# A change to a kernel

A Trainium2 kernel in Tile for eight cores. Each change is traced through the code before it is run; then its result is given, and at the end why.

## The inputs

From the reference program:

~~~python
kernel_name = 'mk_vit_tower_d1_tok_img768_r4_e442e7'
~~~

The reference program's inputs, by name, type and shape, before any split over the cores:

~~~text
x: bfloat16 [64, 3, 224, 224]
L0_tok_W: bfloat16 [192, 768]
L0_tok_b: bfloat16 [192]
L0_attn_qkv_w: bfloat16 [576, 192]
L0_attn_qkv_b: bfloat16 [576]
L0_attn_ln_g: bfloat16 [192]
L0_attn_ln_b: bfloat16 [192]
L0_ffn_W1: bfloat16 [8, 768, 192]
L0_ffn_b1: bfloat16 [8, 768]
L0_ffn_W2: bfloat16 [8, 192, 768]
L0_ffn_b2: bfloat16 [8, 192]
L0_ffn_Wr1: bfloat16 [192, 192]
L0_ffn_br1: bfloat16 [192]
L0_ffn_Wr2: bfloat16 [8, 192]
L0_ffn_br2: bfloat16 [8]
~~~

## The kernel

This version passes the check below.

~~~python
import contextlib
import itertools
import concourse.bass as bass
from concourse import mybir
from concourse.masks import make_identity
from concourse.replica_groups import get_cc_xor_peer_info
BF = mybir.dt.bfloat16
F32 = mybir.dt.float32
I32 = mybir.dt.int32
U32 = mybir.dt.uint32
ACTF = mybir.ActivationFunctionType
ALU = mybir.AluOpType
AX = mybir.AxisListType
CORES = ("core_a", "core_b", "hbm")
RG = [list(range(8))]
NB = 8
NT = 196
H2 = 98
D = 192
NE = 8
CAP = NB // 2 * NT
UNIT = 256
NU = 14
ROW = 196
NF = 11
EPS = 1e-5
BIG = float(1 << 20)
def input_shard_spec():
    return {
        "x": (CORES, None, None, None),
        "L0_ffn_W1": (CORES, None, None),
        "L0_ffn_b1": (CORES, None),
        "L0_ffn_W2": (CORES, None, None),
    }
def kernel(tc, ins, outs):
    nc = tc.nc
    V, S, G, T = nc.vector, nc.scalar, nc.gpsimd, nc.tensor
    out = outs[0]
    st = contextlib.ExitStack()
    with tc.sbuf_pool(name="const", bufs=1) as cp, \
         st:
        ps2 = st.enter_context(tc.psum_pool(name="ps2", bufs=2))
        ps1 = st.enter_context(tc.psum_pool(name="ps1", bufs=3))
        psa = st.enter_context(tc.psum_pool(name="psa", bufs=1))
        ap = st.enter_context(tc.sbuf_pool(name="attn", bufs=1))
        wp = st.enter_context(tc.sbuf_pool(name="work", bufs=2))
        def P2(dt=F32):
            return ps2.tile([128, 2, 512 if dt == F32 else 1024], dt, name="p2" + ("f" if dt == F32 else "b"), tag="p2")
        def P1(dt=F32):
            return ps1.tile([128, 512 if dt == F32 else 1024], dt, name="p1" + ("f" if dt == F32 else "b"), tag="p1")
        flip = [0]
        def evac(dst, src):
            flip[0] ^= 1
            if flip[0]:
                S.copy(dst, src)
            else:
                V.tensor_copy(dst, src)
        xv = ins["x"].rearrange("b c (hp ph) w -> (b c hp) (ph w)", ph=16)
        xt = [wp.tile([84, 16 * 224], BF, name=f"x{i}", tag="x", bufs=3) for i in range(4)]
        def bc(ap1d, p, n):
            return ap1d.rearrange("(o n) -> o n", o=1).broadcast_to([p, n])
        def row(nm):
            return ins[nm].rearrange("(o n) -> o n", o=1)
        S.preload_act_table_set("natural_log_exp_and_others")
        wt_raw = ap.tile([96, 2, 768], BF, name="wt_raw", tag="s2")
        nc.scalar.dma_start(wt_raw[:], ins["L0_tok_W"].rearrange("(a p) f -> p a f", p=96))
        for hh in range(2):
            nc.sync.dma_start(xt[0][:, hh * 1792:(hh + 1) * 1792], xv[0:84, hh * 1792:(hh + 1) * 1792])
        qkv_raw = ap.tile([96, 6, 192], BF, name="qkv_raw", tag="s3")
        nc.scalar.dma_start(qkv_raw[:], ins["L0_attn_qkv_w"].rearrange("(a p) f -> p a f", p=96))
        tokb = ap.tile([H2, 192], BF, name="tokb")
        nc.sync.dma_start(tokb[:], bc(ins["L0_tok_b"], H2, 192))
        rows = cp.tile([8, 256], BF, name="rows")
        V.memset(rows[:], 0.0)
        qbr = cp.tile([3, 2, 64], BF, name="qbr")
        nc.sync.dma_start(qbr[:], ins["L0_attn_qkv_b"][0:384].rearrange("(s m f) -> m s f", s=2, m=3))
        nc.sync.dma_start(rows[0:1, 0:192], row("L0_attn_ln_g"))
        nc.sync.dma_start(rows[1:2, 0:192], row("L0_attn_ln_b"))
        nc.sync.dma_start(xt[1][:], xv[84:168, :])
        nc.sync.dma_start(rows[2:3, 0:192], row("L0_ffn_br1"))
        bvb = ap.tile([H2, 192], BF, name="bvb")
        nc.sync.dma_start(bvb[:], bc(ins["L0_attn_qkv_b"][384:576], H2, 192))
        w1_raw = ap.tile([128, 6, 192], BF, name="w1_raw")
        nc.sync.dma_start(w1_raw[:], ins["L0_ffn_W1"].rearrange("e (a p) d -> p (e a) d", p=128))
        nc.sync.dma_start(xt[2][:], xv[168:252, :])
        w2_raw = ap.tile([96, 2, 768], BF, name="w2_raw", tag="s2")
        nc.sync.dma_start(w2_raw[:], ins["L0_ffn_W2"].rearrange("e (a p) f -> p (e a) f", p=96))
        wr1_raw = ap.tile([96, 2, 192], BF, name="wr1_raw")
        nc.sync.dma_start(wr1_raw[:], ins["L0_ffn_Wr1"].rearrange("(a p) d -> p a d", p=96))
        wr2_raw = ap.tile([8, 192], BF, name="wr2_raw")
        nc.sync.dma_start(wr2_raw[:], ins["L0_ffn_Wr2"][:, :])
        br2b = cp.tile([H2, 8], BF, name="br2b")
        nc.sync.dma_start(br2b[:], bc(ins["L0_ffn_br2"], H2, 8))
        nc.sync.dma_start(xt[3][:], xv[252:336, :])
        ident = cp.tile([128, 128], BF, name="ident")
        make_identity(nc, ident[:])
        epsb = {}
        for nm, val in (("a", EPS * EPS), ("b", EPS)):
            t = cp.tile([128, 1], F32, name="eps" + nm)
            V.memset(t[:], val)
            epsb[nm] = t
        onesf = cp.tile([128, 128], BF, name="onesf")
        V.memset(onesf[:], 1.0)
        runs = []
        for i in range(2):
            t = cp.tile([128, 8], F32, name=f"run{i}")
            V.memset(t[:], 0.0)
            runs.append(t)
        PTW = 2 * 392 + 32
        pts = []
        for i in range(4):
            t = ap.tile([H2, PTW], BF, name=f"pt{i}")
            V.memset(t[:, 784:PTW], 0.0)
            pts.append(t)
        tts, vas, bufn = [], [], [0]
        for i in range(3):
            t = ap.tile([128, 2, 2, 198], BF, name=f"tt{i}")
            V.memset(t[:, :, :, 0:198:197], 0.0)
            tts.append(t)
            t = ap.tile([H2, 2, 2, 12, 17], BF, name=f"va{i}")
            V.memset(t[:, :, :, :, 16:17], 1.0)
            vas.append(t)
        wqk = ap.tile([128, 3, 2, 384], BF, name="wqk")
        V.memset(wqk[:], 0.0)
        wvv = ap.tile([128, 2, 192], BF, name="wvv")
        V.memset(wvv[:], 0.0)
        h0 = cp.tile([H2, 16, 192], F32, name="h0")
        h = cp.tile([H2, 16, 192], F32, name="h")
        recs = cp.tile([H2, 8, 24], F32, name="recs")
        yb = cp.tile([H2, 16, 2, ROW], BF, name="yb")
        xs = [nc.dram_tensor(f"xs_rows{i}", [6656, ROW], BF) for i in range(2)]
        yt = [nc.dram_tensor(f"yt_rows{i}", [2 * CAP, D], BF) for i in range(2)]
        w1a = cp.tile([97, 8, 1536], BF, name="w1a")
        w2a = cp.tile([128, 8, 1152], BF, name="w2a")
        b2z = cp.tile([128, 8, 192], BF, name="b2z")
        ones1 = cp.tile([128, 128], BF, name="ones1")
        ltri = cp.tile([H2, H2], BF, name="ltri")
        iota8 = cp.tile([H2, 8], F32, name="iota8")
        iotau = cp.tile([128, NU], F32, name="iotau")
        iotas = cp.tile([128, 2], F32, name="iotas")
        iotak = cp.tile([128, 4], F32, name="iotak")
        ebase = cp.tile([128, 8], F32, name="ebase")
        xus = [cp.tile([97, 2, UNIT], BF, name=f"xu{i}") for i in range(4)]
        def late_constants():
            G.iota(iota8[:], [[1, 8]], base=0, channel_multiplier=0, allow_small_or_imprecise_dtypes=True)
            G.iota(ebase[:], [[CAP, 8]], base=0, channel_multiplier=0, allow_small_or_imprecise_dtypes=True)
            G.affine_select(out=ltri[:], in_=onesf[0:H2, 0:H2], pattern=[[1, H2]], compare_op=ALU.is_gt, fill=0.0,
                            base=0, channel_multiplier=-1)
            for hf in range(2):
                G.iota(yb[:, 8 * hf:8 * hf + 8].bitcast(I32)[:, :, :, 96:97].rearrange("p a b o -> p a (b o)"), [[2 * H2, 8], [1, 2]], base=0, channel_multiplier=2)
            G.memset(yb[:, :, :, 195:196], 0.0)
            zt = cp.tile([128, 4 * ROW], BF, name="zt")
            V.memset(zt[:], 0.0)
            for hf in range(2):
                nc.sync.dma_start(xs[hf][:, :].rearrange("(p a b) f -> p a (b f)", p=128, b=4), zt[:].unsqueeze(1).broadcast_to([128, 13, 4 * ROW]))
            yield
            G.iota(iotau[:], [[1, NU]], base=0, channel_multiplier=0, allow_small_or_imprecise_dtypes=True)
            G.iota(iotas[:], [[128, 2]], base=0, channel_multiplier=1, allow_small_or_imprecise_dtypes=True)
            G.iota(iotak[:], [[UNIT, 4]], base=0, channel_multiplier=0, allow_small_or_imprecise_dtypes=True)
            V.memset(b2z[:], 0.0)
            nc.sync.dma_start(b2z[0:1, :, :], ins["L0_ffn_b2"].rearrange("(o e) d -> o e d", o=1))
            G.memset(ones1[:], 0.0)
            G.memset(ones1[0:1, :], 1.0)
            for t in xus:
                G.memset(t[96:97, :, :], 1.0)
            yield
        SYNC = mybir.DependencyInfo(mybir.DependencyClass.Sync, mybir.DependencyReason.DATA)
        scat = {}
        def scatter(key, **kw):
            i = G.indirect_dma_start(in_offset=None, **kw)
            for j in scat.setdefault(key, []):
                tc.declare_no_dep(i.ins, j.ins, reason="disjoint rows")
            scat[key].append(i)
        def after_scatters(key, inst):
            for j in scat[key]:
                tc.add_manual_dep(inst.ins, j.ins.name, SYNC, reason="rows of every scatter")
        tokw = ap.tile([128, 3, 2, 192], BF, name="tokw")
        wt_re = ap.tile([96, 2, 3, 2, 128], BF, name="wt_re", tag="s1")
        for a in range(2):
            for t3 in range(3):
                src = wt_raw[:, a, t3 * 256:(t3 + 1) * 256].rearrange("p (pw q) -> p q pw", pw=16)
                dst = wt_re[:, a, t3].rearrange("p hf (ph pw) -> p (hf ph) pw", pw=16)
                (S.copy if a else V.tensor_copy)(dst, src)
        for t3 in range(3):
            p = P1(BF)
            for hf in range(2):
                for a in range(2):
                    T.transpose(p[:, (hf * 2 + a) * 96:(hf * 2 + a + 1) * 96], wt_re[:, a, t3, hf, :], ident[0:96, 0:96])
            evac(tokw[:, t3].rearrange("p a b -> p (a b)"), p[:, 0:384])
        cols = cp.tile([128, 2, 8], F32, name="cols")
        brc = cp.tile([96, 2, 8], F32, name="brc")
        qkb = cp.tile([128, 2, 2, 3], F32, name="qkb")
        def prepare_qkv():
            V.tensor_copy(rows[:, 192:256], rows[:, 128:192])
            p = P1(BF)
            for c in range(2):
                T.transpose(p[:, c * 8:c * 8 + 8], rows[:, c * 128:(c + 1) * 128], ident[0:8, 0:8])
                T.transpose(p[0:96, 16 + c * 8:24 + c * 8], rows[:, c * 96:(c + 1) * 96], ident[0:8, 0:8])
            V.tensor_copy(cols[:].rearrange("p a b -> p (a b)"), p[:, 0:16])
            V.tensor_copy(brc[:].rearrange("p a b -> p (a b)"), p[0:96, 16:32])
            dup = wp.tile([96, 6, 128], BF, name="dup", bufs=1)
            V.tensor_copy(dup[:].rearrange("p a (r j) -> p a r j", r=2),
                          qkv_raw[:, :, 128:192].unsqueeze(2).broadcast_to([96, 6, 2, 64]))
            for blk in range(6):
                p = P1(BF)
                T.transpose(p[:, 0:96], qkv_raw[:, blk, 0:128], ident[0:96, 0:96])
                T.transpose(p[:, 96:192], dup[:, blk, :], ident[0:96, 0:96])
                if blk < 4:
                    s, hb = blk // 2, (blk % 2) * 6
                    dst = wqk[:, :, s, :].rearrange("p k (h r j) -> p k h r j", h=12, r=2)[:, :, hb:hb + 6]
                    src = p[:, 0:192].rearrange("p (c h j) -> p c h j", c=2, h=6)
                    sa, sb = (0.3, -0.05) if s == 0 else (1.0, 1.0)
                    S.mul(dst[:, 0, :, 0, :], src[:, 0], sa)
                    V.tensor_scalar_mul(dst[:, 2, :, 1, :], src[:, 0], sb)
                    S.mul(dst[0:64, 1, :, 0, :], src[0:64, 1], sa)
                    V.tensor_scalar_mul(dst[64:128, 1, :, 1, :], src[64:128, 1], sb)
                else:
                    V.tensor_copy(wvv[:, 0, (blk - 4) * 96:(blk - 3) * 96], p[:, 0:96])
                    V.tensor_copy(wvv[0:64, 1, (blk - 4) * 96:(blk - 3) * 96], p[0:64, 96:192])
            for s in range(2):
                t = cp.tile([3, 2, 4, 2, 16], BF, name=f"qbs{s}")
                src = qbr[:, s, :].rearrange("m (h j) -> m h j", h=4)
                sa, sb = (0.3, -0.05) if s == 0 else (1.0, 1.0)
                V.tensor_scalar_mul(t[:, 0, :, 0, :], src, sa)
                V.tensor_scalar_mul(t[:, 0, :, 1, :], src, 3.0 * sb)
                V.memset(t[:, 1, :, 0, :], 0.0)
                V.tensor_scalar_mul(t[:, 1, :, 1, :], src, -sb)
                p = P1(BF)
                for r in range(2):
                    T.transpose(p[:, r * 4:r * 4 + 3], t[:, r].rearrange("p a b c -> p (a b c)"), ident[0:3, 0:3])
                V.tensor_copy(qkb[:, s], p[:, 0:8].rearrange("p (a b) -> p a b", a=2)[:, :, 0:3])
        def prepare_late():
            pass
        wr1 = cp.tile([96, 2, 192], BF, name="wr1")
        wr2 = cp.tile([96, 2, 8], BF, name="wr2")
        def experts():
            w1m = ap.tile([97, 2, 768], BF, name="w1m", tag="s1")
            w2m = ap.tile([128, 6, 192], BF, name="w2m", tag="s3")
            V.memset(w1m[96:97, 1, :], 0.0)
            nc.sync.dma_start(w1m[96:97, 0, :], ins["L0_ffn_b1"][:, :])
            for dc in range(2):
                p = P1(BF)
                for a in range(6):
                    T.transpose(p[0:96, a * 128:(a + 1) * 128], w1_raw[:, a, dc * 96:(dc + 1) * 96], ident[:])
                S.copy(w1m[0:96, dc], p[0:96, 0:768])
                yield
            for q in range(2):
                p = P1(BF)
                for f in range(3):
                    for a in range(2):
                        fc = q * 3 + f
                        T.transpose(p[:, f * 192 + a * 96:f * 192 + (a + 1) * 96], w2_raw[:, a, fc * 128:(fc + 1) * 128], ident[0:96, 0:96])
                V.tensor_copy(w2m[:, q * 3:(q + 1) * 3].rearrange("p f d -> p (f d)"), p[:, 0:576])
                yield
            p = P1(BF)
            for dc in range(2):
                for a in range(2):
                    T.transpose(p[0:96, (dc * 2 + a) * 96:(dc * 2 + a + 1) * 96], wr1_raw[:, a, dc * 96:(dc + 1) * 96], ident[0:96, 0:96])
            V.tensor_copy(wr1[:].rearrange("p a b -> p (a b)"), p[0:96, 0:384])
            p = P1(BF)
            for dc in range(2):
                T.transpose(p[0:96, dc * 8:dc * 8 + 8], wr2_raw[:, dc * 96:(dc + 1) * 96], ident[0:8, 0:8])
            V.tensor_copy(wr2[:].rearrange("p a b -> p (a b)"), p[0:96, 0:16])
            yield
            gather["ctx"] = tc.collective(replica_groups=RG, shared_outs=[w1a[:], w2a[:]], sems=1)
            cc = gather["cc"] = gather["ctx"].__enter__()
            gather["n"] = cc.remote_dma_broadcast_einops(w1a[:], w1m[:].rearrange("p a b -> p (a b)"), remote_sem=cc.sems[0], repeat="R p f -> S p R f")
            gather["n"] += cc.remote_dma_broadcast_einops(w2a[:], w2m[:].rearrange("p a b -> p (a b)"), remote_sem=cc.sems[0], repeat="R p f -> S p R f")
            yield
        def experts_wait():
            cc = gather["cc"]
            cc.wait_inc(cc.sems[0], gather["n"], acquire=[w1a[:], w2a[:]])
            gather["ctx"].__exit__(None, None, None)
            yield
        gather = {}
        def rstd_of(mv, n, scale, bias, nm):
            r = wp.tile([H2, n], F32, name="rs" + nm)
            S.activation(r[:], mv[:, :, 1], ACTF.Ln, bias=epsb[nm][0:H2, :], scale=scale)
            S.activation(r[:], r[:], ACTF.Exp, scale=-0.5)
            return r
        ptn = [0]
        def stage_tok(pr):
            xT = wp.tile([128, 2, 2, 588], BF, name="xT", bufs=1)
            xr = wp.tile([84, 14, 2, 128], BF, name="xr", bufs=1)
            for hf in range(2):
                sx = xt[pr][:, hf * 1792:(hf + 1) * 1792].rearrange("p (ph wp pw) -> p wp ph pw", ph=8, wp=14)
                dx = xr[:, :, hf, :].rearrange("p wp (ph pw) -> p wp ph pw", pw=16)
                for b in range(2):
                    (G if pr else V).tensor_copy(dx[:, 7 * b:7 * b + 7], sx[:, 7 * b:7 * b + 7])
            yield
            for hf in range(2):
                dst = xT[:, hf].rearrange("p i (r b w) -> p b (i r) w", b=2, w=7)
                for b in range(2):
                    p = P1(BF)
                    for w in range(7):
                        T.transpose(p[:, w * 84:(w + 1) * 84], xr[:, b * 7 + w, hf, :], ident[0:84, 0:84])
                    (V.tensor_copy if b and hf else S.copy)(dst[:, b], p[:, 0:588].rearrange("p (w r) -> p r w", w=7))
                    yield
            for im in range(2):
                p = P1()
                pv = p[0:H2, 0:384].rearrange("p (c e) -> p c e", c=2)
                for c in range(2):
                    for k in range(6):
                        hf, t3 = k // 3, k % 3
                        lhsT = xT[:, hf, im, :].rearrange("p (n c t) -> p c t n", t=3, c=2)[:, c, t3, :]
                        T.matmul(pv[:, c], lhsT=lhsT, rhs=tokw[:, t3, hf, :], start=(k == 0), stop=(k == 5))
                    if c == 0:
                        yield
                ci = (2 * pr + im) * 2
                V.tensor_add(h0[:, ci:ci + 2, :], pv, tokb[:].unsqueeze(1).broadcast_to([H2, 2, 192]))
                yield
        def ln_stats(x, ci, n):
            st = wp.tile([H2, n, 6], F32, name="st")
            mv = wp.tile([H2, n, 2], F32, name="mv")
            for c in range(n):
                V.bn_stats(st[:, c, :], x[:, ci + c, :])
                V.bn_aggr(mv[:, c, :], st[:, c, :])
            return mv
        def stage_qkv(pr, res, i0=0, ni=2):
            ci, n = pr * 4 + 2 * i0, 2 * ni
            mv = ln_stats(h0, ci, n)
            rs = rstd_of(mv, n, 1.0 + EPS, EPS * EPS, "a")
            yield
            z = wp.tile([H2, n, 256], BF, name="z", bufs=1)
            nb = wp.tile([H2, n], F32, name="nb")
            V.tensor_scalar_mul(nb[:], mv[:, :, 0], -1.0)
            V.tensor_tensor(nb[:], nb[:], rs[:], ALU.mult)
            for c in range(n):
                S.activation(z[:, c, 0:192], h0[:, ci + c, :], ACTF.Identity, bias=nb[:, c:c + 1], scale=rs[:, c:c + 1])
                V.tensor_copy(z[:, c, 192:256], z[:, c, 128:192])
            slot = bufn[0] % 3
            bufn[0] += 1
            tt = tts[slot][:, :, 0:ni]
            yield
            p = P1(BF)
            pv = p[:, 0:392 * ni].rearrange("p (k i c n) -> p k i c n", k=2, i=ni, c=2)
            for c in range(n):
                for k in range(2):
                    T.transpose(pv[:, k, c // 2, c % 2, :], z[:, c, k * 128:(k + 1) * 128], ident[0:H2, 0:H2])
            tv = tt[:, :, :, 1:197].rearrange("p k i (n c) -> p k i c n", c=2)
            S.activation(tv[:, 0], pv[:, 0], ACTF.Identity, bias=cols[:, 0, 1:2], scale=cols[:, 0, 0:1])
            V.tensor_scalar(tv[:, 1], pv[:, 1], cols[:, 1, 0:1], cols[:, 1, 1:2], ALU.mult, ALU.add)
            yield
            va = vas[slot]
            for im in range(ni):
                p = P1()
                pv = p[0:H2, 0:384].rearrange("p (c e) -> p c e", c=2)
                for c in range(2):
                    for k in range(2):
                        T.matmul(pv[:, c], lhsT=tt[:, k, im, 1 + c:197:2] if c == 0 else tt[:, k, im, 2:198:2], rhs=wvv[:, k, :], start=(k == 0), stop=(k == 1))
                V.tensor_tensor(va[:, im, :, :, 0:16], pv.rearrange("p c (h j) -> p c h j", h=12),
                                bvb[:].rearrange("p (h j) -> p h j", h=12).unsqueeze(1).broadcast_to([H2, 2, 12, 16]), ALU.add)
                yield
            sh = wp.tile([128, 2, ni, 196], BF, name="sh", bufs=1)
            bx = wp.tile([128, ni, 196], BF, name="bx")
            V.tensor_tensor(sh[:], tt[:, :, :, 0:196], tt[:, :, :, 2:198], ALU.add)
            V.tensor_tensor(tt[64:128, 1, :, 1:197], sh[64:128, 1], tt[64:128, 1, :, 1:197], ALU.add)
            V.tensor_tensor(bx[:], sh[:, 0], tt[:, 0, :, 1:197], ALU.add)
            yield
            qk = wp.tile([128, 2, 3, ni, 196], BF, name="qk")
            for m in range(3):
                for s in range(2):
                    p = P1()
                    mv3 = (tt[:, 0, :, 1:197], tt[:, 1, :, 1:197], bx[:])
                    for k in range(3):
                        T.matmul(p[:, 0:196 * ni].rearrange("p (i n) -> p i n", i=ni), lhsT=wqk[:, k, s, m * 128:(m + 1) * 128], rhs=mv3[k], start=(k == 0), stop=(k == 2))
                    dv = qk[:, s, m].rearrange("p i (c n) -> p i c n", c=2)
                    sv = p[:, 0:196 * ni].rearrange("p (i n c) -> p i c n", i=ni, c=2)
                    if s == 0:
                        S.activation(dv, sv, ACTF.Identity, bias=qkb[:, s, 0, m:m + 1])
                    else:
                        V.tensor_scalar_add(dv, sv, qkb[:, s, 0, m:m + 1])
                    if s == 0:
                        yield
                e = qk[:, :, m, :, 0:196:195]
                V.tensor_tensor(e, e, qkb[:, :, 1, m:m + 1].unsqueeze(3).broadcast_to([128, 2, ni, 2]), ALU.add)
                yield
            for i in range(ni):
                res[(pr, i0 + i)] = (qk[:, 0, :, i, :], qk[:, 1, :, i, :], va[:, i])
        def stage_attn(pr, res, ims=(0, 1), exact=False):
            for im in ims:
                qt, kt, va = res[(pr, im)]
                av = psa.tile([128, 512], F32, name="av")
                avv = av[:, 0:408].rearrange("p (n h j) -> p n h j", n=2, h=12)
                prev = None
                def values(g, pt):
                    for hh in range(2):
                        hd = g * 2 + hh
                        for n in range(2):
                            for mc in range(2):
                                o = hh * 392 + mc * 196 + n * H2
                                T.matmul(avv[:, n, hd, :], lhsT=pt[:, o:o + 128], rhs=va[:, mc, hd, :], start=(mc == 0), stop=(mc == 1))
                for g in range(6):
                    m, r0 = g // 2, (g % 2) * 64
                    pt = pts[ptn[0] % 4]
                    ptn[0] += 1
                    sp = P2()
                    for hh in range(2):
                        r = r0 + hh * 32
                        a, b = (qt, kt) if exact else (kt, qt)
                        for mc in range(2):
                            T.matmul(sp[0:H2, hh, mc * 196:(mc + 1) * 196], lhsT=a[r:r + 32, m, mc * H2:(mc + 1) * H2],
                                     rhs=b[r:r + 32, m, :], start=True, stop=True, tile_position=(r, 0))
                    if not exact:
                        S.activation(pt[:, 0:784].rearrange("p (h n) -> p h n", h=2), sp[0:H2, :, 0:392], ACTF.Exp)
                    else:
                        sv = sp[0:H2, :, 0:392].rearrange("p h (n m) -> p h n m", n=2)
                        nm = wp.tile([H2, 2, 2], F32, name="nm")
                        V.tensor_reduce(nm[:], sv, AX.X, ALU.max)
                        V.tensor_scalar_mul(nm[:], nm[:], -1.0)
                        pn = wp.tile([H2, 2, 2, 196], BF, name="pn", bufs=1)
                        for hh in range(2):
                            for n in range(2):
                                S.activation(pn[:, hh, n], sv[:, hh, n], ACTF.Exp, bias=nm[:, hh, n:n + 1])
                        pp = P1(BF)
                        for hh in range(2):
                            for mc in range(2):
                                for n in range(2):
                                    o = hh * 392 + mc * 196 + n * H2
                                    T.transpose(pp[0:H2, o:o + H2], pn[:, hh, n, mc * H2:(mc + 1) * H2], ident[0:H2, 0:H2])
                        V.tensor_copy(pt[:, 0:784], pp[0:H2, 0:784])
                    if prev:
                        values(*prev)
                    prev = (g, pt)
                    yield
                values(*prev)
                rec = recs[:, 2 * pr + im].rearrange("p (n h) -> p n h", n=2)
                V.reciprocal(rec, avv[0:H2, :, :, 16])
                o = wp.tile([H2, 2, 12, 16], F32, name="o")
                V.tensor_tensor(o[:], avv[0:H2, :, :, 0:16], rec.unsqueeze(3).broadcast_to([H2, 2, 12, 16]), ALU.mult)
                ci = (2 * pr + im) * 2
                V.tensor_tensor(h[:, ci:ci + 2, :], h0[:, ci:ci + 2, :], o[:].rearrange("p n h j -> p n (h j)"), ALU.add)
                yield
        def stage_route(ci, n, res):
            run = runs[ci // 8]
            mv = ln_stats(h, ci, n)
            rs = rstd_of(mv, n, 1.0, EPS, "b")
            yield
            nb = wp.tile([H2, n], F32, name="nb")
            V.tensor_scalar_mul(nb[:], mv[:, :, 0], -1.0)
            V.tensor_tensor(nb[:], nb[:], rs[:], ALU.mult)
            for c in range(n):
                hv = h[:, ci + c, :].unsqueeze(1).broadcast_to([H2, 2, 192])
                if c % 2:
                    S.activation(yb[:, ci + c, :, 0:192], hv, ACTF.Identity, bias=nb[:, c:c + 1], scale=rs[:, c:c + 1])
                else:
                    V.tensor_scalar(yb[:, ci + c, :, 0:192], hv, mv[:, c, 0:1], rs[:, c:c + 1], ALU.subtract, ALU.mult)
            yield
            p = P1(BF)
            pv = p[0:96, 0:196 * n].rearrange("p (k n) -> p k n", k=2)
            for c in range(n):
                for k in range(2):
                    T.transpose(pv[:, k, c * H2:(c + 1) * H2], yb[:, ci + c, 0, k * 96:(k + 1) * 96], ident[0:H2, 0:H2])
            yT = wp.tile([96, 2, H2 * n], BF, name="yT")
            S.copy(yT[:, 0], pv[:, 0])
            V.tensor_copy(yT[:, 1], pv[:, 1])
            yield
            rT = wp.tile([96, 2, H2 * n], BF, name="rT")
            for m in range(2):
                p = P1()
                for k in range(2):
                    T.matmul(p[0:96, 0:H2 * n], lhsT=wr1[:, k, m * 96:(m + 1) * 96], rhs=yT[:, k, :], start=(k == 0), stop=(k == 1))
                if m == 0:
                    S.activation(rT[:, m], p[0:96, 0:H2 * n], ACTF.Relu, bias=brc[:, m, 2:3])
                else:
                    V.tensor_scalar(rT[:, m], p[0:96, 0:H2 * n], brc[:, m, 2:3], 0.0, ALU.add, ALU.max)
                yield
            p = P1()
            pv = p[0:H2, 0:8 * n].rearrange("p (c e) -> p c e", c=n)
            for c in range(n):
                for k in range(2):
                    T.matmul(pv[:, c], lhsT=rT[:, k, c * H2:(c + 1) * H2], rhs=wr2[:, k, :], start=(k == 0), stop=(k == 1))
            sc = wp.tile([H2, n, 8], F32, name="sc")
            V.tensor_tensor(sc[:], pv, br2b[:].unsqueeze(1).broadcast_to([H2, n, 8]), ALU.add)
            mx = wp.tile([H2, n, 8], F32, name="mx")
            ix = wp.tile([H2, n, 8], U32, name="ix")
            for c in range(n):
                V.max(mx[:, c, :], sc[:, c, :])
                V.max_index(ix[:, c, :], mx[:, c, :], sc[:, c, :])
            ixf = wp.tile([H2, 2, n], F32, name="ixf")
            V.tensor_copy(ixf[:], ix[:, :, 0:2].rearrange("p c k -> p k c"))
            oh = wp.tile([H2, 2 * n, 8], F32, name="oh")
            V.tensor_tensor(oh[:], iota8[:].unsqueeze(1).broadcast_to([H2, 2 * n, 8]),
                            ixf[:].rearrange("p k c -> p (k c)").unsqueeze(2).broadcast_to([H2, 2 * n, 8]), ALU.is_equal)
            mk = wp.tile([H2, n, 8], BF, name="mk")
            V.tensor_tensor(mk[:], oh[:, 0:n, :], oh[:, n:2 * n, :], ALU.add)
            yield
            pr_ = P1()
            rk = pr_[0:H2, 0:8 * n]
            T.matmul(rk, lhsT=ltri[:], rhs=mk[:].rearrange("p c e -> p (c e)"), start=True, stop=False)
            for j in range(1, n):
                T.matmul(pr_[0:H2, 8 * j:8 * n], lhsT=onesf[0:H2, 0:H2], rhs=mk[:, 0:n - j, :].rearrange("p c e -> p (c e)"),
                         start=False, stop=(j == n - 1))
            tot = P1()
            for c in range(n):
                T.matmul(tot[:, 0:8], lhsT=onesf[0:H2, :], rhs=mk[:, c, :], start=(c == 0), stop=(c == n - 1))
            yield
            base = wp.tile([H2, 8], F32, name="base")
            V.tensor_tensor(base[:], run[0:H2, :], ebase[0:H2, :], ALU.add)
            pos = wp.tile([H2, n, 8], F32, name="pos")
            V.tensor_tensor(pos[:], rk.rearrange("p (c e) -> p c e", c=n), base[:].unsqueeze(1).broadcast_to([H2, n, 8]), ALU.add)
            V.tensor_tensor(run[:], run[:], tot[:, 0:8], ALU.add)
            for k in range(2):
                V.tensor_tensor(oh[:, n * k:n * k + n, :], oh[:, n * k:n * k + n, :], pos[:], ALU.mult)
            pf = wp.tile([H2, 2 * n], F32, name="pf")
            V.tensor_reduce(pf[:], oh[:], AX.X, ALU.add)
            pi = wp.tile([H2, 2 * n], U32, name="pi", bufs=4)
            V.tensor_copy(pi[:], pf[:])
            d = wp.tile([H2, n], F32, name="d")
            V.tensor_tensor(d[:], mx[:, :, 1], mx[:, :, 0], ALU.subtract)
            S.activation(d[:], d[:], ACTF.Exp)
            w = wp.tile([H2, 2, n], F32, name="w")
            V.tensor_scalar_add(w[:, 0], d[:], 1.0)
            V.reciprocal(w[:, 0], w[:, 0])
            V.tensor_tensor(w[:, 1], w[:, 0], d[:], ALU.mult)
            V.tensor_copy(yb[:, ci:ci + n, :, 194], w[:].rearrange("p k c -> p c k"))
            res[ci] = pi
            yield
        def stage_scatter(ci, n, res, key="x"):
            pi = res[ci]
            hf = ci // 8
            for c in range(n):
                for k in range(2):
                    scatter(key + str(hf), out=xs[hf][:, :], out_offset=bass.IndirectOffsetOnAxis(ap=pi[:, k * n + c:k * n + c + 1], axis=0),
                                         in_=yb[:, ci + c, k, :], bounds_check=NE * CAP - 1, oob_is_err=False)
                yield
        inv = [cp.tile([128, NU, 2], I32, name=f"inv{i}") for i in range(2)]
        meta = [cp.tile([1, 2, NU], I32, name=f"meta{i}") for i in range(2)]
        nui = [cp.tile([1, 1], I32, name=f"nui{i}") for i in range(2)]
        def plan_units(hf):
            run = runs[hf]
            cmp_ = wp.tile([128, 8, 4], F32, name="cmp", bufs=1)
            V.tensor_tensor(cmp_[:], run[:].unsqueeze(2).broadcast_to([128, 8, 4]), iotak[:].unsqueeze(1).broadcast_to([128, 8, 4]), ALU.is_gt)
            ue = wp.tile([128, 8], F32, name="ue", bufs=1)
            V.tensor_reduce(ue[:], cmp_[:], AX.X, ALU.add)
            uc = wp.tile([128, 8], F32, name="uc", bufs=1)
            V.tensor_tensor_scan(uc[:], onesf[:, 0:8], ue[:], 0.0, ALU.mult, ALU.add)
            V.tensor_copy(nui[hf][:], uc[0:1, 7:8])
            c1 = wp.tile([128, NU, 8], F32, name="c1", bufs=1)
            V.tensor_tensor(c1[:], uc[:].unsqueeze(1).broadcast_to([128, NU, 8]), iotau[:].unsqueeze(2).broadcast_to([128, NU, 8]), ALU.is_le)
            et = wp.tile([128, NU], F32, name="et", bufs=1)
            V.tensor_reduce(et[:], c1[:], AX.X, ALU.add)
            V.tensor_scalar_min(et[:], et[:], 7.0)
            c2 = wp.tile([128, NU, 8], F32, name="c2", bufs=1)
            V.tensor_tensor(c2[:], c1[:], ue[:].unsqueeze(1).broadcast_to([128, NU, 8]), ALU.mult)
            jt = wp.tile([128, NU], F32, name="jt", bufs=1)
            V.tensor_reduce(jt[:], c2[:], AX.X, ALU.add)
            V.tensor_tensor(jt[:], iotau[:], jt[:], ALU.subtract)
            ucx = wp.tile([128, 8], F32, name="ucx", bufs=1)
            V.tensor_tensor(ucx[:], uc[:], ue[:], ALU.subtract)
            V.tensor_tensor(c2[:], ucx[:].unsqueeze(1).broadcast_to([128, NU, 8]), iotau[:].unsqueeze(2).broadcast_to([128, NU, 8]), ALU.is_le)
            V.tensor_tensor(c2[:], c2[:], c1[:], ALU.subtract)
            V.tensor_tensor(c2[:], c2[:], run[:].unsqueeze(1).broadcast_to([128, NU, 8]), ALU.mult)
            ct = wp.tile([128, NU], F32, name="ct", bufs=1)
            V.tensor_reduce(ct[:], c2[:], AX.X, ALU.add)
            jt2 = wp.tile([128, NU], F32, name="jt2", bufs=1)
            V.tensor_scalar_mul(jt2[:], jt[:], float(UNIT))
            V.tensor_tensor(ct[:], ct[:], jt2[:], ALU.subtract)
            invf = wp.tile([128, NU, 2], F32, name="invf", bufs=1)
            V.tensor_tensor(invf[:], iotas[:].unsqueeze(1).broadcast_to([128, NU, 2]), ct[:].unsqueeze(2).broadcast_to([128, NU, 2]), ALU.is_ge)
            V.tensor_scalar_mul(inv[hf][:], invf[:], BIG)
            V.tensor_copy(meta[hf][:, 0, :], et[0:1, :])
            V.tensor_scalar_mul(c2[0:1, :, 0], et[0:1, :], float(CAP))
            V.tensor_tensor(c2[0:1, :, 0], c2[0:1, :, 0], jt2[0:1, :], ALU.add)
            V.tensor_scalar_min(meta[hf][:, 1, :], c2[0:1, :, 0], float(NE * CAP))
        w1v = w1a[:].rearrange("p e (k f) -> p e k f", k=2)
        w2v = w2a[:].rearrange("p e (f d) -> p e f d", f=6)
        def stage_units(hf, a, b, pool, bank, key="y", xkeys=("x",)):
            us, di, gf, md, ex = {}, {}, {}, {}, {}
            def unit_load(u):
                r = nc.sync.value_load(meta[hf][0:1, 1, u:u + 1], min_val=0, max_val=NE * CAP)
                us[u] = pool.tile([128, 2, ROW], BF, name="us", bufs=6)
                ld = nc.sync.dma_start(us[u][:], xs[hf][bass.ds(r, UNIT), :].rearrange("(s p) f -> p s f", p=128))
                for k in xkeys:
                    after_scatters(k + str(hf), ld)
            def unit_in(u):
                p = bank("pt", BF)
                pv = p[0:96, 0:2 * UNIT].rearrange("p (k n) -> p k n", k=2)
                for s in range(2):
                    for k in range(2):
                        T.transpose(pv[:, k, s * 128:(s + 1) * 128], us[u][:, s, k * 96:(k + 1) * 96], ident[:])
                V.tensor_copy(xus[u % 4][0:96], pv)
                di[u] = pool.tile([128, 2], U32, name="di", bufs=4)
                V.tensor_tensor(di[u][:], us[u][:].bitcast(I32)[:, :, 96:97].rearrange("p s o -> p (s o)"), inv[hf][:, u, :], ALU.max)
                gf[u] = pool.tile([128, 2], F32, name="gf", bufs=4)
                V.tensor_copy(gf[u][:], us[u][:, :, 194])
            def unit_mid(u):
                e = ex[u] = T.value_load(meta[hf][0:1, 0, u:u + 1], min_val=0, max_val=7)
                xu = xus[u % 4]
                md[u] = pool.tile([128, 6, UNIT], BF, name="md", tag="x", bufs=3)
                for q in range(3):
                    p = bank("pm", F32)[:].rearrange("p (f n) -> p f n", f=2)
                    for f in range(2):
                        fc = q * 2 + f
                        for k in range(2):
                            kk = 97 if k == 0 else 96
                            T.matmul(p[:, f], lhsT=w1v[0:kk, bass.ds(e, 1), k, fc * 128:(fc + 1) * 128].rearrange("p a b -> p (a b)"),
                                     rhs=xu[0:kk, k, :], start=(k == 0), stop=(k == 1))
                    if q != 1:
                        S.activation(md[u][:, 2 * q:2 * q + 2], p, ACTF.Relu)
                    else:
                        V.tensor_scalar_max(md[u][:, 2 * q:2 * q + 2], p, 0.0)
                    yield
            def unit_out(u):
                e = ex[u]
                p = bank("py", F32)
                pv = p[:, 0:384].rearrange("p (s d) -> p s d", s=2)
                yw = pool.tile([128, 2, 192], BF, name="yw", bufs=3)
                for s in range(2):
                    for fc in range(6):
                        T.matmul(pv[:, s], lhsT=md[u][:, fc, s * 128:(s + 1) * 128], rhs=w2v[:, bass.ds(e, 1), fc, :].rearrange("p a b -> p (a b)"),
                                 start=(fc == 0), stop=False)
                    T.matmul(pv[:, s], lhsT=ones1[:], rhs=b2z[:, bass.ds(e, 1), :].rearrange("p a b -> p (a b)"), start=False, stop=True)
                    if s == 0:
                        yield
                S.mul(yw[:, 0], pv[:, 0], gf[u][:, 0:1])
                V.tensor_scalar_mul(yw[:, 1], pv[:, 1], gf[u][:, 1:2])
                for s in range(2):
                    scatter(key + str(hf), out=yt[hf][:, :], out_offset=bass.IndirectOffsetOnAxis(ap=di[u][:, s:s + 1], axis=0),
                            in_=yw[:, s, :], bounds_check=2 * CAP - 1, oob_is_err=False)
                yield
            for t in range(a - 5, b):
                if a <= t + 5 < b:
                    unit_load(t + 5)
                if a <= t + 2 < b:
                    unit_in(t + 2)
                    yield
                if a <= t + 1 < b:
                    yield from unit_mid(t + 1)
                if a <= t < b:
                    yield from unit_out(t)
        def attn_bank(nm, dt):
            return P1(dt)
        def drain(g):
            for _ in g:
                pass
        def turns(*gens):
            gens = list(gens)
            while gens:
                for g in list(gens):
                    if next(g, 1) == 1:
                        gens.remove(g)
                    else:
                        yield
        def weave(fg, *streams):
            due = [0.0] * len(streams)
            for _ in fg:
                for i, (g, rate) in enumerate(streams):
                    due[i] += rate
                    while due[i] >= 1:
                        due[i] -= 1
                        next(g, 1)
        def check_sums():
            rv = recs[:].rearrange("p a b -> p (a b)")
            ext = wp.tile([H2, 2], F32, name="ext")
            V.tensor_reduce(ext[:, 0:1], rv, AX.X, ALU.max)
            V.tensor_reduce(ext[:, 1:2], rv, AX.X, ALU.min)
            bad = wp.tile([H2, 2], BF, name="bad")
            V.tensor_scalar(bad[:, 0:1], ext[:, 0:1], 1e12, None, ALU.is_gt)
            V.tensor_scalar(bad[:, 1:2], ext[:, 1:2], 1e-30, None, ALU.is_lt)
            p = P1()
            T.matmul(p[0:1, 0:2], lhsT=onesf[0:H2, 0:1], rhs=bad[:], start=True, stop=True)
            V.tensor_reduce(badn[:], p[0:1, 0:2], AX.X, ALU.add)
            V.tensor_copy(badi[:], badn[:])
            V.tensor_scalar(speci[:], nui[0][:], float(NF), None, ALU.is_gt)
            V.tensor_tensor(speci[:], speci[:], badi[:], ALU.add)
        badn = cp.tile([1, 1], F32, name="badn")
        badi = cp.tile([1, 1], I32, name="badi")
        speci = cp.tile([1, 1], I32, name="speci")
        def planning(hf):
            plan_units(hf)
            yield
        res, rt = {}, {}
        drain(stage_tok(0))
        prepare_qkv()
        drain(stage_qkv(0, res, 0, 1))
        chain = itertools.chain
        def routed(ci, n):
            return chain(stage_route(ci, n, rt), stage_scatter(ci, n, rt))
        bg = chain(stage_qkv(0, res, 1, 1), stage_tok(1))
        weave(stage_attn(0, res, (0,)), (bg, 20 / 7))
        drain(bg)
        bg = stage_qkv(1, res)
        b2 = chain(experts(), late_constants(), stage_tok(2))
        weave(stage_attn(0, res, (1,)), (bg, 2), (b2, 2))
        drain(turns(bg, b2))
        bg, b2 = chain(stage_qkv(2, res, 0, 1), stage_tok(3)), routed(0, 4)
        weave(stage_attn(1, res, (0,)), (b2, 2), (bg, 20 / 7))
        drain(turns(b2, bg))
        bg, b2 = stage_qkv(2, res, 1, 1), routed(4, 2)
        weave(stage_attn(1, res, (1,)), (b2, 2), (bg, 2))
        drain(turns(b2, bg))
        ffn = stage_units(0, 0, NF, wp, attn_bank)
        bg, b2 = stage_qkv(3, res, 0, 1), chain(routed(6, 2), planning(0), experts_wait())
        weave(stage_attn(2, res, (0,)), (b2, 2), (bg, 2))
        drain(turns(b2, bg))
        bg = stage_qkv(3, res, 1, 1)
        weave(stage_attn(2, res, (1,)), (bg, 2), (ffn, 1))
        drain(bg)
        bg = routed(8, 4)
        weave(stage_attn(3, res, (0,)), (bg, 2), (ffn, 2.6))
        drain(bg)
        bg = routed(12, 2)
        weave(stage_attn(3, res, (1,)), (bg, 2), (ffn, 2.6))
        check_sums()
        weave(chain(bg, routed(14, 2)), (ffn, 2))
        plan_units(1)
        drain(ffn)
        special = nc.values_load(speci[0:1, 0:1], min_val=0, max_val=256)
        with tc.If(special > 0, preferred_fallthrough_block=False):
            unsafe = nc.values_load(badi[0:1, 0:1], min_val=0, max_val=256)
            with tc.If(unsafe > 0, preferred_fallthrough_block=False):
                for hf in range(2):
                    V.memset(runs[hf][:], 0.0)
                    for pr in (2 * hf, 2 * hf + 1):
                        drain(stage_qkv(pr, res))
                        drain(stage_attn(pr, res, exact=True))
                        drain(stage_route(pr * 4, 4, rt))
                        drain(stage_scatter(pr * 4, 4, rt, "f"))
                    plan_units(hf)
                    if hf == 0:
                        drain(stage_units(0, 0, NF, wp, attn_bank, "g", ("x", "f")))
            drain(stage_units(0, NF, NU, wp, attn_bank, "h", ("x", "f")))
        st.close()
        wp = st.enter_context(tc.sbuf_pool(name="work2", bufs=2, reuse_waits="tile"))
        pst = st.enter_context(tc.psum_pool(name="pst", bufs=2, reuse_waits="tile"))
        psm = st.enter_context(tc.psum_pool(name="psm", bufs=4, reuse_waits="tile"))
        psy = st.enter_context(tc.psum_pool(name="psy", bufs=2, reuse_waits="tile"))
        pools = {"pt": pst, "pm": psm, "py": psy}
        def ffn_bank(nm, dt):
            return pools[nm].tile([128, 512 if dt == F32 else 1024], dt, name=nm)
        used = nc.values_load(nui[1][0:1, 0:1], min_val=0, max_val=NU)
        fin = [wp.tile([H2, 4, 192], BF, name=f"fin{q}", bufs=1) for q in range(4)]
        every = [wp.tile([H2, 8, 4 * 192], BF, name=f"every{q}", bufs=1) for q in range(4)]
        ov = out.rearrange("(r q b) (p c) d -> q p r b (c d)", r=8, q=4, c=2)
        def stage_combine(q, keys):
            ytv = yt[q // 2][:, :].rearrange("(c p k) d -> p c k d", p=H2, k=2)
            yy = wp.tile([H2, 4, 2, 192], BF, name="yy", bufs=4)
            ld = (nc.scalar if q == 3 else nc.sync).dma_start(yy[:], ytv[:, 4 * (q % 2):4 * (q % 2) + 4])
            for k in keys:
                after_scatters(k, ld)
            yield
            for b in range(2):
                p = ffn_bank("py", F32)
                pv = p[0:H2, 0:384].rearrange("p (c d) -> p c d", c=2)
                for k in range(2):
                    T.matmul(pv, lhsT=ident[0:H2, 0:H2], rhs=yy[:, 2 * b:2 * b + 2, k, :], start=(k == 0), stop=(k == 1))
                c = 4 * q + 2 * b
                V.tensor_tensor(fin[q][:, 2 * b:2 * b + 2, :], pv, h[:, c:c + 2, :], ALU.add)
                yield
        def hand_over(cc, qs):
            for arm in tc.SwitchCoreId([mybir.EngineType.Pool, mybir.EngineType.SP]):
                rank = arm.logical % 8
                if rank:
                    peer = get_cc_xor_peer_info(arm.logical, rank, node_id_4=arm.node_id_4)
                    for q in qs:
                        cc.remote_dma(every[q][:, rank, :], fin[q][:].rearrange("p a b -> p (a b)"), remote_sem=cc.sems[q],
                                      pid=peer.peer_pid, routing_id=peer.peer_routing_id, dma_engine_mask=peer.peer_dma_mask)
                else:
                    total = sum(bin(get_cc_xor_peer_info(arm.logical, r, node_id_4=arm.node_id_4).peer_dma_mask).count("1") for r in range(1, 8))
                    if qs[0] == 0:
                        cc.wait_entry_barrier(synchronizes=[e[:] for e in every])
                    for q in qs:
                        cc.wait_inc(cc.sems[q], total, acquire=[every[q][:]])
                        nc.sync.dma_start(ov[q, :, 0], fin[q][:].rearrange("p (b c) d -> p b (c d)", b=2))
                        for b in range(2):
                            nc.sync.dma_start(ov[q, :, 1:8, b], every[q][:, 1:8].rearrange("p r (b x) -> p r b x", b=2)[:, :, b])
        ffn = stage_units(1, 0, NF, wp, ffn_bank)
        comb = chain(stage_combine(0, ("y0", "g0", "h0")), stage_combine(1, ("y0", "g0", "h0")))
        for _ in range(12):
            next(ffn, 1)
        for _ in range(6):
            next(comb, 1)
            next(ffn, 1)
        with tc.collective(replica_groups=RG, shared_outs=[e[:] for e in every], sems=4) as cc:
            hand_over(cc, (0, 1))
            drain(ffn)
            with tc.If(used > NF, preferred_fallthrough_block=False):
                drain(stage_units(1, NF, NU, wp, ffn_bank))
            for g in (stage_combine(2, ("y1",)), stage_combine(3, ("y1",))):
                drain(g)
            hand_over(cc, (2, 3))
~~~

## The check

Each version is built for the chip and then run in the instruction-level simulator with its race detector on. The run must end, and the outputs must be finite and agree with the reference within bounds. A version can fail by a data race, a semaphore race, a deadlock, NaN or inf, wrong values, a read of memory that it has not written, or a refusal by the build. The simulator fills memory that was never written with NaN and refuses most reads of bytes that still belong to an earlier tile. Tile gives a tile its slot at its first write; tiles of one tag take their slots in the order in which the code first writes them, while other ready work may be reordered; a deadlock over slots is found when the kernel is built.

## Change 1, to the kernel above

~~~diff
--- before.py
+++ after.py
@@ -677,35 +677,36 @@
         chain = itertools.chain
         def routed(ci, n):
             return chain(stage_route(ci, n, rt), stage_scatter(ci, n, rt))
-        bg = chain(stage_qkv(0, res, 1, 1), stage_tok(1))
-        weave(stage_attn(0, res, (0,)), (bg, 20 / 7))
-        drain(bg)
-        bg = stage_qkv(1, res)
-        b2 = chain(experts(), late_constants(), stage_tok(2))
-        weave(stage_attn(0, res, (1,)), (bg, 2), (b2, 2))
-        drain(turns(bg, b2))
-        bg, b2 = chain(stage_qkv(2, res, 0, 1), stage_tok(3)), routed(0, 4)
-        weave(stage_attn(1, res, (0,)), (b2, 2), (bg, 20 / 7))
-        drain(turns(b2, bg))
-        bg, b2 = stage_qkv(2, res, 1, 1), routed(4, 2)
-        weave(stage_attn(1, res, (1,)), (b2, 2), (bg, 2))
-        drain(turns(b2, bg))
-        ffn = stage_units(0, 0, NF, wp, attn_bank)
-        bg, b2 = stage_qkv(3, res, 0, 1), chain(routed(6, 2), planning(0), experts_wait())
-        weave(stage_attn(2, res, (0,)), (b2, 2), (bg, 2))
-        drain(turns(b2, bg))
-        bg = stage_qkv(3, res, 1, 1)
-        weave(stage_attn(2, res, (1,)), (bg, 2), (ffn, 1))
-        drain(bg)
-        bg = routed(8, 4)
-        weave(stage_attn(3, res, (0,)), (bg, 2), (ffn, 2.6))
-        drain(bg)
-        bg = routed(12, 2)
-        weave(stage_attn(3, res, (1,)), (bg, 2), (ffn, 2.6))
-        check_sums()
-        weave(chain(bg, routed(14, 2)), (ffn, 2))
-        plan_units(1)
-        drain(ffn)
+        with tc.manual_schedule(engines={mybir.EngineType.PE}):
+            bg = chain(stage_qkv(0, res, 1, 1), stage_tok(1))
+            weave(stage_attn(0, res, (0,)), (bg, 20 / 7))
+            drain(bg)
+            bg = stage_qkv(1, res)
+            b2 = chain(experts(), late_constants(), stage_tok(2))
+            weave(stage_attn(0, res, (1,)), (bg, 2), (b2, 2))
+            drain(turns(bg, b2))
+            bg, b2 = chain(stage_qkv(2, res, 0, 1), stage_tok(3)), routed(0, 4)
+            weave(stage_attn(1, res, (0,)), (b2, 2), (bg, 20 / 7))
+            drain(turns(b2, bg))
+            bg, b2 = stage_qkv(2, res, 1, 1), routed(4, 2)
+            weave(stage_attn(1, res, (1,)), (b2, 2), (bg, 2))
+            drain(turns(b2, bg))
+            ffn = stage_units(0, 0, NF, wp, attn_bank)
+            bg, b2 = stage_qkv(3, res, 0, 1), chain(routed(6, 2), planning(0), experts_wait())
+            weave(stage_attn(2, res, (0,)), (b2, 2), (bg, 2))
+            drain(turns(b2, bg))
+            bg = stage_qkv(3, res, 1, 1)
+            weave(stage_attn(2, res, (1,)), (bg, 2), (ffn, 1))
+            drain(bg)
+            bg = routed(8, 4)
+            weave(stage_attn(3, res, (0,)), (bg, 2), (ffn, 2.6))
+            drain(bg)
+            bg = routed(12, 2)
+            weave(stage_attn(3, res, (1,)), (bg, 2), (ffn, 2.6))
+            check_sums()
+            weave(chain(bg, routed(14, 2)), (ffn, 2))
+            plan_units(1)
+            drain(ffn)
         special = nc.values_load(speci[0:1, 0:1], min_val=0, max_val=256)
         with tc.If(special > 0, preferred_fallthrough_block=False):
             unsafe = nc.values_load(badi[0:1, 0:1], min_val=0, max_val=256)
~~~

### Trace

1. The diff has one hunk. It wraps the schedule from `bg = chain(stage_qkv(0, res, 1, 1), stage_tok(1))` through `drain(ffn)` in `with tc.manual_schedule(engines={mybir.EngineType.PE}):`. All inner lines are the same, re-indented. No shape, index, bank or semaphore expression changes. Affected: the order of TensorE instructions in that span, and so the slots those instructions wait on or release, among them tags `p1` (3 bufs), `p2` (2), `av` (1), `qk` (2), `z`, `xT` and `x` (`md`).

2. What does the new name do? Its body is not printed. Its name and its `engines={PE}` argument say that TensorE instructions keep the order in which the code writes them, while other engines stay freely scheduled. The following steps use that reading. The scheduler previously could place ready TensorE work ahead of TensorE work that waits for a slot.

3. Do contexts still nest? `gather["ctx"].__enter__()` is called in `experts()`, drained by the second `drain(turns(bg, b2))`; `__exit__` is called in `experts_wait()`, drained before `stage_qkv(3, res, 1, 1)`. Both fall inside the new block, and `ffn` is created and drained inside it. No context crosses the new boundary.

4. Fixed TensorE order becomes dangerous where a TensorE write waits for a slot whose release needs a later TensorE instruction. The first suspects are `p1` tiles held across a `yield`. In `stage_tok`, `if c == 0: yield` leaves one tile half written. In the second weave, two steps of `stage_qkv(1, res)` can intervene, each with at most one `P1()` that is evacuated in the same step. One held tile leaves two of three slots to use, so this place advances. `unit_out` also holds one across `if s == 0: yield`, and the same count applies.

5. `stage_route` writes `pr_` and `tot`, then yields. Their readers are VectorE lines (`V.tensor_tensor(pos[:], rk...` and `V.tensor_tensor(run[:], run[:], tot[:, 0:8]...`), which need no later matmul. VectorE is outside the manual set, so these can run while TensorE waits. Even with one half-written tile held, the total is 3 slots, and two of them drain through VectorE.

6. Next, `qk = wp.tile([128, 2, 3, ni, 196], BF, name="qk")`: `wp` has `bufs=2`, no override, and one tag. Tiles in code order: Q1 = qkv(0, image 0), Q2 = qkv(0, image 1), Q3 = qkv(1, both images), Q4 = qkv(2, image 0), Q5 = qkv(2, image 1), Q6 and Q7 = pair 3. `res[...]` keeps slices of each until `stage_attn` has issued its score matmuls.

7. First trips. Q2 is written during attention on Q1: two live, two slots. Q3 is written during `stage_attn(0, res, (1,))`: Q1 is finished, Q2 is live, so Q3 takes Q1's slot. Q4 is written during `stage_attn(1, res, (0,))`: Q2 is finished, Q3 is live. All of these fit.

8. Q5 is written in `weave(stage_attn(1, res, (1,)), (b2, 2), (bg, 2))` with `bg = stage_qkv(2, res, 1, 1)`. Live then: Q3, read by this very attention for image 1, and Q4, wanted later by `stage_attn(2, res, (0,))`. Both slots are taken. Q5's first write must wait until Q3's last reader, the score matmul of g=5.

9. The weave by hand. One step of the attention issues one g; then two steps of `b2`, then two of `bg`. The steps of `bg` with ni=1 are: 1 statistics, 2 `z`, 3 transposes, 4 `va`, 5 `sh`/`bx`, 6 m0 s0, 7 m0 s1, 8 m1 s0, 9 m1 s1, 10 m2 s0, 11 m2 s1.
   - After g0: steps 1, 2. After g1: 3, 4. After g2: 5, 6.
   - After g3: 7, 8. After g4: 9, 10. After g5: 11 and the end.
   So steps 6 to 10 all precede the g=5 scores in code order.

10. What holds `p1` there? Each of steps 6 to 11 does `p = P1()`, three matmuls, then one evacuation into `dv`, a slice of Q5 (`S.activation(dv, sv, ...)` or `V.tensor_scalar_add(dv, sv, ...)`). While Q5 has no slot, none of these evacuations can run.
    - Step 6 (after g2): slot one of `p1`, stuck.
    - Round after g3: `b2` steps 7 and 8 of `routed(4, 2)` use two `p1` tiles, which VectorE frees as in step 5. Then `bg` step 7 takes a second slot, stuck; step 8 takes the third, stuck.
    - Round after g4: `b2` steps 9 and 10 are scatters with no `p1`. `bg` step 9 writes a fourth `p1` tile: no slot is free.

11. Can anything break this? The step 9 matmul on TensorE waits for one of three `p1` tiles. Those wait for ScalarE or VectorE evacuation into Q5. Q5 waits for Q3. Q3 waits for the g=5 scores `T.matmul(sp[0:H2, hh, ...], lhsT=a[r:r + 32, m, ...]`, with m=2, from `res[(1, 1)]`. On TensorE, g=5 stands after step 9. The loop closes. Freedom on ScalarE and VectorE does not help, since the missing input is a slot.

12. Why does the earlier version escape? The g=5 scores need only a `p2` tile, Q3 and preceding exponentials; none needs `p1`. The free scheduler can issue g=4 and g=5 ahead of step 9, then Q3 is released, Q5 gets its slot and the evacuations follow. The manual order removes exactly that move.

13. Remaining places. Q7 during `stage_attn(2, res, (1,))` has the same shape: Q5 is being read and Q6 is live. Q6 during `stage_attn(2, res, (0,))` likewise meets live Q4 and Q5. For `ffn`, `md` (tag `x`, 3 bufs) has two tiles live, t and t+1; `us` at most 4 of 6; `di` at most 3 of 4. These are not extra faults.

14. Weighing. No new memory access, operand or semaphore appears, so races, wrong values and uninitialised reads have no source in the diff. The slot cycle over `qk` (2) and `p1` (3) is certain on every schedule that keeps TensorE in code order, and a slot cycle is found at build. The reading of the unprinted `manual_schedule` is the only uncertainty. The forecast is a deadlock, first met at Q5.

Verdict before the run: it deadlocks (chance of passing: 9 in 100).

### Result

The version deadlocked.

~~~text
concourse.bass_interp.DeadlockException: Deadlock detected!
Tile qk_1466 (needed by I-1471, InstActivation from kernel.py::370) is waiting for a slot of tag 'qk' (without tag= or offset=, a tile's tag is its name) of pool 'work' (bufs=2); all of that tag's slots are held by qk_1135, qk_832.
Tile p1f_1548 (needed by I-1549, InstMatmult from kernel.py::366) is waiting for a slot of tag 'p1' of pool 'ps1' (bufs=3); all of that tag's slots are held by p1f_1467, p1f_1511, p1f_1517.
If the tiles on a line above must be live at the same time, raise bufs= for their tag or give some of them another tag.
Core 0, ins I-1516, InstTensorTensor from kernel.py::376 deadlocked waiting for instruction I-1515, InstTensorScalarPtr from kernel.py::372 to complete in instruction I-1516
Core 0, ins I-1516, InstTensorTensor from kernel.py::376 deadlocked waiting for instruction I-1471, InstActivation from kernel.py::370 to complete in instruction I-1516
Core 0, ins I-1521, InstActivation from kernel.py::370 deadlocked waiting for instruction I-1516, InstTensorTensor from kernel.py::376 to complete in instruction I-1521
Core 0, ins I-1550, InstMatmult from kernel.py::366 deadlocked waiting for instruction I-1549, InstMatmult from kernel.py::366 to start in instruction I-1550
Core 0, ins I-1551, InstMatmult from kernel.py::366 deadlocked waiting for instruction I-1550, InstMatmult from kernel.py::366 to start in instruction I-1551
Core 0, ins I-1552, InstTensorScalarPtr from kernel.py::372 deadlocked waiting for instruction I-1551, InstMatmult from kernel.py::366 to complete in instruction I-1552
Core 0, ins I-1553, InstTensorTensor from kernel.py::376 deadlocked waiting for instruction I-1515, InstTensorScalarPtr from kernel.py::372 to complete in instruction I-1553
Core 0, ins I-1553, InstTensorTensor from kernel.py::376 deadlocked waiting for instruction I-1521, InstActivation from kernel.py::370 to complete in instruction I-1553
[cut]
~~~

## Trying a fix

Steps 8 to 11 found it: qk_1466 is Q5, kept out of the two slots by qk_832 (Q3) and qk_1135 (Q4); p1f_1548 is the fourth `p1` tile, behind p1f_1467, p1f_1511 and p1f_1517. A third `qk` slot also covers Q6 and Q7.

~~~diff
--- before.py
+++ after.py
@@ -358,5 +358,5 @@
             V.tensor_tensor(bx[:], sh[:, 0], tt[:, 0, :, 1:197], ALU.add)
             yield
-            qk = wp.tile([128, 2, 3, ni, 196], BF, name="qk")
+            qk = wp.tile([128, 2, 3, ni, 196], BF, name="qk", bufs=3)
             for m in range(3):
                 for s in range(2):
~~~

No more than three `qk` tiles are live at once: Q3 to Q5, Q4 to Q6, Q5 to Q7. Evacuations then never wait for later scores. The slot adds 4704 bytes per partition to roughly 203000, under about 212990 usable. The remaining `p1` tiles held across a `yield` are at most one half-written tile plus two that VectorE frees. A second slot cycle or an allocator margin not counted is the risk, and it weighs less than the fault removed. Chance of passing: 86 in 100.

The patched version passed the check.

The run confirms that a third `qk` slot is enough for the schedule in the TensorE order of change 1, Q6 and Q7 included; the patched version was not run on a chip. The patch cures the fault. It keeps every line of the change and gives up 4704 bytes per partition. The pass shows that the space sufficed, not the exact total of roughly 203000. The code shows no further place to mend.

## Why change 1 failed

The rule: on a fixed queue, an instruction that waits for a slot must not precede the instruction whose completion lets that slot drain. It comes from the slot counts and the code order; the message prints the two slot waits and, down to the cut, waits of instructions on one another, and the code places the release behind the blocked matmul. Before the change the same lines passed, because TensorE could take the g=5 scores first.

On a chip. The build stops while the instructions are being ordered, so no program exists and nothing reaches a chip.

The trace in hindsight. The forecast was right, by the right cause. Steps 8 to 11 decided it. The ids agree: 39 lie between I-1471 and p1f_1511, which are 14 for the g=3 attention step, 6 for the rank step and 19 for the step after it, as step 9's rounds require.

Step 4 is false in "two steps of `stage_qkv(1, res)` can intervene": the half-written tile comes at `b2`'s fourteenth `next`, and `bg`, with twelve yields, ended at its thirteenth. Nothing rests on it. Step 3 is false in "drained by the second `drain(turns(bg, b2))`": that line occurs once, and the third round of the weave before it already calls `__enter__`. Both calls are still inside the block.

Step 2 guessed the meaning of the unprinted `manual_schedule`; the result supports it. Step 12's account of the free order is an inference, and it is wrong to count g=4 in the removed move: the g=4 scores stand ahead of step 9 in code order too. Step 13's like cases at Q6 and Q7 were not run with two slots; the patched version gives them the third slot as well.

To carry over. When a change pins an engine to code order, count for each tag the tiles live at each interleaved step, and check that no instruction on that engine that must wait for a slot stands before the one whose completion lets that slot drain.
